# A change to a kernel

A Trainium2 kernel in Tile for eight cores. Each change is traced through the code before it is run; then its result is given, and at the end why.

## The inputs

From the reference program:

~~~python
kernel_name = 'mk_macaron_d1_jaxref_r8_4e8ae1'
~~~

The reference program's inputs, by name, type and shape, before any split over the cores:

~~~text
L0_attn_x: bfloat16 [4, 512, 128]
L0_attn_in_proj_w: bfloat16 [512, 128]
L0_attn_conv_w: bfloat16 [256, 1, 4]
L0_attn_conv_b: bfloat16 [256]
L0_attn_x_proj_w: bfloat16 [40, 256]
L0_attn_dt_proj_w: bfloat16 [256, 8]
L0_attn_dt_proj_b: bfloat16 [256]
L0_attn_A_log: bfloat16 [256, 16]
L0_attn_D: bfloat16 [256]
L0_attn_out_proj_w: bfloat16 [128, 256]
L0_ffn_gate_w: bfloat16 [8, 128]
L0_ffn_w1: bfloat16 [8, 512, 128]
L0_ffn_w2: bfloat16 [8, 128, 512]
L0_ffn_w3: bfloat16 [8, 512, 128]
~~~

## The kernel

This version passes the check below.

~~~python
from itertools import zip_longest
from concourse import mybir
import concourse.bass as bass
F32 = mybir.dt.float32
BF = mybir.dt.bfloat16
I32 = mybir.dt.int32
U32 = mybir.dt.uint32
AF = mybir.ActivationFunctionType
OP = mybir.AluOpType
AX = mybir.AxisListType
ET = mybir.EngineType
ALL8 = [list(range(8))]
def input_shard_spec():
    quarter = ("core_b", "hbm")
    return {
        "L0_attn_x": ("core_a", quarter, None),
        "L0_attn_A_log": (quarter, None),
        "L0_attn_dt_proj_w": (quarter, None),
        "L0_attn_dt_proj_b": (quarter,),
        "L0_attn_D": (quarter,),
    }
def weave(*gens):
    for _ in zip_longest(*gens):
        pass
def run(gen):
    for _ in gen:
        pass
def kernel(tc, ins, outs):
    nc = tc.nc
    ins = {k: v[(slice(None),) * len(v.shape)] for k, v in ins.items()}
    with tc.sbuf_pool(name="w", bufs=1) as wp, tc.sbuf_pool(name="a", bufs=1) as ap, \
            tc.sbuf_pool(name="d", bufs=3) as dp, tc.psum_pool(name="ps", bufs=1) as ps:
        with tc.manual_schedule(engines={ET.PE, ET.Activation, ET.DVE, ET.SP}):
            body(tc, nc, ins, outs, wp, ap, dp, ps)
def body(tc, nc, ins, outs, wp, ap, dp, ps):
    V, S, G, T = nc.vector, nc.scalar, nc.gpsimd, nc.tensor
    def pbank(tag="h", bufs=4, dt=F32, shape=(128, 512)):
        return ps.tile(list(shape), dt, name="ps_" + tag, tag=tag, bufs=bufs)
    def mbank(dt=F32, shape=(128, 512)):
        return pbank(tag="m", bufs=1, dt=dt, shape=shape)
    def ybank(shape=(128, 512)):
        return pbank(tag="y", bufs=1, shape=shape)
    def abank(shape=(128, 512)):
        return pbank(tag="acc", bufs=2, shape=shape)
    pool_ops = []
    def abank_bf(shape):
        return pbank(tag="acc", bufs=2, dt=BF, shape=shape)
    x_bf = ap.tile([128, 2, 128], BF, name="x_bf")
    gw = wp.tile([8, 128], BF, name="gw")
    w1T = wp.tile([128, 1, 4096], BF, name="w1T")
    w3T = wp.tile([128, 1, 4096], BF, name="w3T")
    w2T = wp.tile([128, 4, 1024], BF, name="w2T")
    w1f = ins["L0_ffn_w1"].rearrange("e f h -> (e f) h")
    w3f = ins["L0_ffn_w3"].rearrange("e f h -> (e f) h")
    w2f = ins["L0_ffn_w2"].rearrange("e h f -> (e h) f")
    alog = wp.tile([64, 16], BF, name="alog")
    ipn = wp.tile([128, 4, 128], BF, name="ipn")
    opn = wp.tile([128, 256], BF, name="opn")
    xpn = wp.tile([40, 256], BF, name="xpn")
    dtw = wp.tile([64, 8], BF, name="dtw")
    cw = wp.tile([128, 2, 4], BF, name="cw")
    vec = wp.tile([128, 2], BF, name="vec")
    vq = wp.tile([64, 2], BF, name="vq")
    def ld1(dst, src, a, b):
        nc.sync.dma_start_transpose(out=dst[:, :, a * 512:b * 512], in_=src[a * 512:b * 512])
    def ld2(a, b):
        nc.sync.dma_start_transpose(out=w2T[:, :, a * 128:b * 128], in_=w2f[a * 128:b * 128])
    nc.sync.dma_start(out=x_bf[:], in_=ins["L0_attn_x"].rearrange("b p c -> p b c"))
    nc.scalar.dma_start(out=gw[:], in_=ins["L0_ffn_gate_w"])
    S.preload_act_table_set("natural_log_exp_and_others")
    def loads():
        for d_, s_ in ((alog[:], ins["L0_attn_A_log"]), (ipn[:], ins["L0_attn_in_proj_w"].rearrange("(c p) h -> p c h", p=128)),
                       (cw[:], ins["L0_attn_conv_w"].rearrange("(c p) o k -> p c (o k)", p=128)),
                       (dtw[:], ins["L0_attn_dt_proj_w"]),
                       (xpn[:], ins["L0_attn_x_proj_w"]),
                       (opn[:], ins["L0_attn_out_proj_w"]),
                       (vec[:], ins["L0_attn_conv_b"].rearrange("(c p) -> p c", p=128)),
                       (vq[:, 0:1], ins["L0_attn_dt_proj_b"].rearrange("(p o) -> p o", o=1)),
                       (vq[:, 1:2], ins["L0_attn_D"].rearrange("(p o) -> p o", o=1))):
            nc.gpsimd.dma_start(out=d_, in_=s_)
        for a, b in ((0, 2), (2, 5), (5, 8)):
            ld1(w1T, w1f, a, b)
            ld1(w3T, w3f, a, b)
            ld2(a, b)
    hot = wp.tile([128, 512], BF, name="hot")
    V.memset(hot[:], 0.0)
    eps_t = wp.tile([128, 1], F32, name="eps_t")
    V.memset(eps_t[:], 1e-5)
    ones = wp.tile([128, 1], BF, name="ones")
    V.memset(ones[:], 1.0)
    onesf = wp.tile([128, 1], F32, name="onesf")
    V.memset(onesf[:], 1.0)
    pid_v = V.partition_id()
    g4 = V.snap((pid_v // 4) * 4)
    half = V.snap((pid_v // 2) % 2)
    oth = V.snap(1 - half)
    vhs = (half, oth)
    sub = V.snap((pid_v % 2) * 64)
    sbo = V.snap(64 - sub)
    subs = (sub, sbo)
    blocks = [[V.snap(hv * 128 + sv) for sv in subs] for hv in vhs]
    def x_own(j):
        return x_bf[:, j, :]
    idb = wp.tile([128, 128], BF, name="idb")
    idf = wp.tile([128, 128], F32, name="idf")
    G.affine_select(out=idf[:], in_=onesf[:].broadcast_to([128, 128]), compare_op=OP.is_equal, fill=0.0, base=0,
                    pattern=[[-1, 128]], channel_multiplier=1)
    V.tensor_copy(idb[:], idf[:])
    iota8 = wp.tile([128, 8], F32, name="iota8")
    G.iota(iota8[:], pattern=[[1, 8]], base=0, channel_multiplier=0, allow_small_or_imprecise_dtypes=True)
    def warm(src, n):
        wpst = ybank()
        for _ in range(n):
            T.matmul(wpst[:, 0:src.free_size()], hot[:, 0:128], src, start=True, stop=True)
    loads()
    def g_stats(xt, js, mv):
        st = dp.tile([128, 2, 6], F32, name="st", tag="st")
        for j in js:
            V.bn_stats(st[:, j, :], xt(j))
        yield
        for j in js:
            V.bn_aggr(mv[:, j, :], st[:, j, :])
        yield
    def g_rstd_dve(mv, r, js):
        jl = slice(js[0], js[-1] + 1)
        n = len(js)
        v = dp.tile([128, n, 1], F32, name="v", tag="v")
        V.tensor_scalar(v[:], mv[:, jl, 1:2], 1e-5, None, OP.add)
        yield
        yb = dp.tile([128, n, 1], I32, name="yb", tag="yb")
        V.tensor_scalar(yb[:], v[:].bitcast(I32), 1, None, OP.logical_shift_right)
        yield
        yi = dp.tile([128, n, 1], I32, name="yi", tag="yi")
        V.tensor_scalar(yi[:], yb[:], -1.0, 1597463007.0, OP.mult, OP.add)
        yield
        y = yi[:].bitcast(F32)
        for it in range(2):
            t1 = dp.tile([128, n, 1], F32, name="t1", tag="t1")
            V.scalar_tensor_tensor(t1[:], y, -0.5, y, OP.mult, OP.mult)
            yield
            t2 = dp.tile([128, n, 1], F32, name="t2", tag="t2")
            V.tensor_tensor(t2[:], t1[:], v[:], OP.mult)
            yield
            yn = r[:, jl, :] if it == 1 else dp.tile([128, n, 1], F32, name="yn", tag="yn")[:]
            V.scalar_tensor_tensor(yn, t2[:], 1.5, y, OP.add, OP.mult)
            y = yn
            yield
    def rstd_act(mv, r, js):
        jl = slice(js[0], js[-1] + 1)
        lv = dp.tile([128, len(js), 1], F32, name="lv", tag="lv")
        S.activation(lv[:], mv[:, jl, 1:2], AF.Ln, bias=eps_t[:])
        S.activation(r[:, jl, :], lv[:], AF.Exp, scale=-0.5)
    def apply_ln(out, xt, mv, r, j):
        V.tensor_scalar(out[:, j, :], xt(j), mv[:, j, 0:1], r[:, j, :], OP.subtract, OP.mult)
    class F:
        pass
    def ffn_state():
        f = F()
        f.mv = ap.tile([128, 2, 2], F32, name="mv", tag="mv", bufs=2)
        f.r = ap.tile([128, 2, 1], F32, name="r", tag="r", bufs=2)
        f.xn = ap.tile([128, 2, 128], F32, name="xn", tag="xn", bufs=2)
        f.xnT = ap.tile([128, 2, 128], BF, name="xnT", tag="xnT", bufs=2)
        f.xnTf = ap.tile([128, 2, 128], F32, name="xnTf", tag="xnTf", bufs=2)
        f.wt = ap.tile([128, 2, 8], BF, name="wt", tag="wt", bufs=2)
        return f
    def transp(f, js, gap):
        pt = mbank(shape=(128, 2, 128))
        for j in js:
            T.transpose(pt[:, j, :], f.xn[:, j, :], idf[:])
        for j in js:
            V.tensor_copy(f.xnT[:, j, :], pt[:, j, :])
        jl = slice(js[0], js[-1] + 1)
        V.tensor_copy(f.xnTf[:, jl, :], pt[:, jl, :])
        warm(hot[:, 0:128], gap)
    def g_gate(f, js):
        n = len(js)
        jl = slice(js[0], js[-1] + 1)
        sp = mbank(shape=(128, n, 8))
        for k, j in enumerate(js):
            T.matmul(sp[:, k, :], f.xnTf[:, j, :], gT[:], start=True, stop=True)
        def tl(name, shape, dt=F32):
            return dp.tile([128] + list(shape), dt, name=name, tag="g_" + name, bufs=2)
        s = sp
        yield
        top = tl("top", (n, 8))
        idx = tl("idx", (n, 8), U32)
        for k in range(n):
            V.max(top[:, k, :], s[:, k, :])
        yield
        for k in range(n):
            V.max_index(idx[:, k, :], top[:, k, :], s[:, k, :])
        SH = [128, n, 2, 8]
        tk = top[:, :, 0:2].unsqueeze(3).broadcast_to(SH)
        d = tl("d", (n, 2, 8))
        V.tensor_tensor(d[:], tk, top[:].unsqueeze(2).broadcast_to(SH), OP.subtract)
        yield
        ab = tl("ab", (n, 8))
        V.scalar_tensor_tensor(ab[:], top[:], -1.0, top[:], OP.mult, OP.max)
        th = tl("th", (n, 2, 8))
        S.activation(th[:], d[:], AF.Tanh, scale=0.5)
        yield
        idxf = tl("idxf", (n, 2))
        V.tensor_copy(idxf[:], idx[:, :, 0:2])
        fac = tl("fac", (n, 2, 8))
        V.tensor_tensor(fac[:], tk, ab[:].unsqueeze(2).broadcast_to(SH), OP.max)
        yield
        oh = tl("oh", (n, 2, 8))
        V.tensor_tensor(oh[:], iota8[:].unsqueeze(1).unsqueeze(1).broadcast_to(SH),
                        idxf[:].unsqueeze(3).broadcast_to(SH), OP.is_equal)
        keep = tl("keep", (n, 2, 8))
        V.scalar_tensor_tensor(keep[:], fac[:], 0.02, d[:], OP.mult, OP.is_ge)
        yield
        den = tl("den", (n, 2, 8))
        V.tensor_scalar(den[:], th[:], 1.0, -0.5, OP.add, OP.mult)
        V.memset(keep[:, :, 1, 0:1], 0.0)
        yield
        V.reciprocal(den[:], den[:])
        num = tl("num", (n, 2, 8))
        V.scalar_tensor_tensor(num[:], th[:], 1.0, keep[:], OP.subtract, OP.mult)
        yield
        ee = tl("ee", (n, 2, 8))
        V.tensor_tensor(ee[:], num[:], den[:], OP.mult)
        yield
        ssum = tl("ssum", (n, 2))
        V.tensor_reduce(ssum[:], ee[:], AX.X, OP.add)
        yield
        V.reciprocal(ssum[:], ssum[:])
        yield
        wk = tl("wk", (n, 2, 8))
        V.tensor_tensor(wk[:], oh[:], ssum[:].unsqueeze(3).broadcast_to(SH), OP.mult)
        yield
        V.tensor_tensor(f.wt[:, jl, :], wk[:, :, 0, :], wk[:, :, 1, :], OP.add)
        yield
    def unit_h1(f, e, j):
        h1 = pbank()
        for c in range(4):
            T.matmul(h1[:, c * 128:(c + 1) * 128], w1T[:, 0, e * 512 + c * 128:e * 512 + (c + 1) * 128],
                     f.xnT[:, j, :], start=True, stop=True)
        s1 = ap.tile([128, 512], BF, name="s1", tag="s1", bufs=16)
        S.activation(s1[:], h1[:], AF.Silu)
        return s1
    def unit_h3(e, rhs, s1, mode):
        h3 = pbank()
        for c in range(4):
            T.matmul(h3[:, c * 128:(c + 1) * 128], w3T[:, 0, e * 512 + c * 128:e * 512 + (c + 1) * 128],
                     rhs, start=True, stop=True)
        hh = ap.tile([128, 512], BF, name="hh", tag="hh", bufs=8)
        if mode != "D":
            t3 = dp.tile([128, 512], BF, name="t3", tag="t3", bufs=4)
            S.copy(t3[:], h3[:])
            if mode == "P":
                pool_ops.append(G.tensor_tensor(hh[:], t3[:], s1[:], OP.mult))
            else:
                V.tensor_tensor(hh[:], t3[:], s1[:], OP.mult)
        else:
            V.tensor_tensor(hh[:], h3[:], s1[:], OP.mult)
        return hh
    def unit_y(e, hh, y, start, stop):
        for c in range(4):
            T.matmul(y, hh[:, c * 128:(c + 1) * 128], w2T[:, c, e * 128:(e + 1) * 128],
                     start=start and c == 0, stop=stop and c == 3)
    idb4 = idb[:].unsqueeze(1).broadcast_to([128, 4, 128])
    vecf = wp.tile([128, 2], F32, name="vecf")
    vqf = wp.tile([64, 2], F32, name="vqf")
    cwo = wp.tile([128, 2, 4], BF, name="cwo")
    wcn = wp.tile([128, 2, 4, 128], BF, name="wcn")
    ipz = wp.tile([128, 1, 128], BF, name="ipz")
    idbr = wp.tile([128, 128], BF, name="idbr")
    xpp = wp.tile([40, 2, 2, 64], BF, name="xpp")
    wc = wp.tile([128, 2, 4, 128], BF, name="wc")
    wz = wp.tile([128, 64], BF, name="wz")
    opT = wp.tile([64, 4, 128], BF, name="opT")
    xpT = wp.tile([128, 2, 32], BF, name="xpT")
    wB = wp.tile([128, 2, 8, 16], BF, name="wB")
    wC = wp.tile([128, 2, 8, 16], BF, name="wC")
    dtwT = wp.tile([8, 64], BF, name="dtwT")
    wdt = wp.tile([128, 2, 64], BF, name="wdt")
    dD = wp.tile([64, 64], BF, name="dD")
    def g_prep():
        for a in range(2):
            V.tensor_copy(idbr[:, 64 * a:64 * a + 64], idb[:, bass.ds(subs[a], 64)])
        for c in range(2):
            V.tensor_copy(cwo[:, c:c + 1, :], cw[:, bass.ds(vhs[c], 1), :])
        yield
        for c in range(2):
            V.tensor_tensor(wcn[:, c], ipn[:, bass.ds(vhs[c], 1), :].broadcast_to([128, 4, 128]),
                            cwo[:, c, :].unsqueeze(2).broadcast_to([128, 4, 128]), OP.mult)
            warm(hot[:], 2)
            tp = pbank(shape=(128, 4, 128))
            for k in range(4):
                T.matmul(tp[:, k], wcn[:, c, k, :], idbr[:], start=True, stop=True)
            S.copy(wc[:, c], tp[:])
            yield
        V.tensor_copy(ipz[:], ipn[:, bass.ds(half + 2, 1), :])
        for c in range(2):
            for a in range(2):
                V.tensor_copy(xpp[:, c, a, :], xpn[:, bass.ds(blocks[c][a], 64)])
        warm(hot[:], 4)
        tz = pbank(shape=(128, 66))
        T.matmul(tz[:, 0:64], ipz[:, 0, :], idbr[:, 0:64], start=True, stop=True)
        T.matmul(tz[:, 64:66], idbr[:], vec[:], start=True, stop=True)
        tp = pbank(dt=BF, shape=(128, 512))
        T.transpose(tp[:8, 0:64], dtw[:], idb[:64, :64])
        for c in range(2):
            T.transpose(tp[:, 64 + c * 40:104 + c * 40], xpp[:, c].rearrange("p a f -> p (a f)"), idb[:40, :40])
        V.tensor_copy(wz[:], tz[:, 0:64])
        for c in range(2):
            V.tensor_copy(vecf[:, c:c + 1], tz[:, bass.ds(vhs[c] + 64, 1)])
        warm(hot[:], 4)
        V.tensor_copy(dtwT[:], tp[:8, 0:64])
        V.tensor_copy(xpT[:], tp[:, 64:144].rearrange("p (c f) -> p c f", c=2)[:, :, 8:40])
        yield
        wps2 = pbank(shape=(128, 2, 64))
        for c in range(2):
            T.matmul(wps2[:, c, :], xpp[0:8, c].rearrange("p a f -> p (a f)"), dtwT[:], start=True, stop=True)
        V.tensor_copy(wdt[:], wps2[:])
        V.tensor_copy(wB[:], xpT[:, :, 0:16].unsqueeze(2).broadcast_to([128, 2, 8, 16]))
        V.tensor_copy(wC[:], xpT[:, :, 16:32].unsqueeze(2).broadcast_to([128, 2, 8, 16]))
        V.tensor_copy(vqf[:], vq[:])
        yield
        tq = pbank(dt=BF, shape=(64, 4, 128))
        for r in range(4):
            T.transpose(tq[:, r], opn[:, r * 64:(r + 1) * 64], idb[:])
        V.tensor_copy(opT[:], tq[:])
        V.tensor_scalar(dD[:], idb[:64, :64], vqf[:, 1:2], None, OP.mult)
        warm(hot[:], 5)
        yield
    f = ffn_state()
    An = wp.tile([64, 16], F32, name="An")
    gT = wp.tile([128, 8], F32, name="gT")
    gps = mbank(dt=BF, shape=(128, 8))
    Ab = wp.tile([64, 16], BF, name="Ab")
    warm(hot[:], 5)
    T.transpose(gps[:], gw[:], idb[:8, :8])
    warm(hot[:], 3)
    for j in range(2):
        run(g_stats(x_own, (j,), f.mv))
        if j:
            V.tensor_copy(gT[:], gps[:])
        rstd_act(f.mv, f.r, (j,))
    S.activation(An[:], alog[:], AF.Exp)
    S.preload_act_table_set("silu_and_others")
    for j in range(2):
        apply_ln(f.xn, x_own, f.mv, f.r, j)
    transp(f, (0, 1), 2)
    V.tensor_scalar(Ab[:], An[:], -1.0, None, OP.mult)
    R = wp.tile([64, 8, 8, 16], BF, name="R")
    RA = wp.tile([64, 8, 8, 16], BF, name="RA")
    E0 = wp.tile([128, 120], BF, name="E0")
    ygs = [ap.tile([64, 8, 128], BF, name="ygs%d" % j) for j in range(2)]
    def select(dst, src):
        G.affine_select(out=dst[:].rearrange("p i a s -> p (i a) s"), in_=src, compare_op=OP.is_equal, fill=0.0,
                        base=0, pattern=[[-1, 64], [0, 16]], channel_multiplier=1)
    def consts_a():
        select(R, ones[:64].unsqueeze(1).broadcast_to([64, 64, 16]))
    def consts_b():
        select(RA, Ab[:].unsqueeze(1).broadcast_to([64, 64, 16]))
    def consts_c():
        G.affine_select(out=E0[:], in_=ones[:].broadcast_to([128, 120]), compare_op=OP.is_ge, fill=0.0, base=16 * 56,
                        pattern=[[-16, 120]], channel_multiplier=1)
        G.affine_select(out=E0[:], in_=E0[:], compare_op=OP.is_ge, fill=0.0, base=15 - 16 * 56,
                        pattern=[[16, 120]], channel_multiplier=-1)
        for j in range(2):
            G.memset(ygs[j][:], 0.0)
    consts_a()
    def g_ffn(f, js, resid, out, order, modes, side_steps, batched, early=0, mid=None, on_done=None, lag=3):
        xs = ap.tile([128, 2, 8, 128], BF, name="xs", tag="xs")
        ready = set()
        st = {"gate": False, "n": 0}
        def g_scale_x(j, q):
            wps = pbank(shape=(128, 4, 128))
            for k in range(4):
                T.matmul(wps[:, k, :], f.wt[:, j, 4 * q + k:4 * q + k + 1].broadcast_to([128, 128]), idb[:],
                         start=True, stop=True)
            V.tensor_tensor(xs[:, j, 4 * q:4 * q + 4, :], wps[:], f.xnT[:, j:j + 1, :].broadcast_to([128, 4, 128]), OP.mult)
            ready.add((j, q))
            yield
        def g_chain():
            yield from g_gate(f, js)
            st["gate"] = True
            yield
            for j in js:
                for q in range(2):
                    if (j, q) not in batched:
                        yield from g_scale_x(j, q)
            if mid is not None:
                while st["n"] < 10:
                    yield
                yield from mid
        chain = g_chain()
        sides = [chain]
        s1, tick, todo = {}, 0, []
        ybanks, ycount = {}, {}
        accs, left = {}, {j: sum(4 if (j, q) in batched else 16 for q in range(2)) for j in js}
        full = dict(left)
        outq = []
        def step_side(n):
            for _ in range(n):
                if sides and next(sides[0], "end") == "end":
                    sides.pop(0)
        def acc_mm(j, a, b):
            if j not in accs:
                accs[j] = abank((128, 128))
            T.matmul(accs[j][:], a, b, start=left[j] == full[j], stop=left[j] == 1)
            left[j] -= 1
            if left[j] == 0:
                V.tensor_tensor(out[:, j, :], accs[j][:], resid(j), OP.add)
                outq.append(j)
                if on_done is not None:
                    sides.append(on_done(j, st))
        def do_y(e, j, hh):
            key = (j, e // 4)
            if key not in batched:
                for c in range(4):
                    acc_mm(j, hh[:, c * 128:(c + 1) * 128], w2T[:, c, e * 128:(e + 1) * 128])
                return
            if key not in ybanks:
                ybanks[key] = ybank((128, 4, 128)) if len(ybanks) % 2 == 0 else mbank(shape=(128, 4, 128))
            unit_y(e, hh, ybanks[key][:, e % 4], True, True)
            ycount[key] = ycount.get(key, 0) + 1
            if ycount[key] == 4:
                todo.append((tick + 1, lambda: do_scale(key)))
        def do_scale(key):
            j, q = key
            while not st["gate"]:
                next(chain)
            sc = ap.tile([128, 4, 128], BF, name="sc", tag="sc", bufs=3)
            V.tensor_tensor(sc[:], ybanks[key][:], f.wt[:, j, 4 * q:4 * q + 4].unsqueeze(2).broadcast_to([128, 4, 128]), OP.mult)
            todo.append((tick + 2, lambda: do_acc(j, sc)))
        def do_acc(j, sc):
            for k in range(4):
                acc_mm(j, idb[:], sc[:, k, :])
        def service():
            for it in sorted([i for i in todo if i[0] <= tick], key=lambda i: i[0]):
                todo.remove(it)
                it[1]()
        for kind, unit in order:
            if kind == "h":
                s1[unit] = unit_h1(f, *unit)
                if st["n"] == 0:
                    step_side(early)
                    yield None
                continue
            tick += 1
            if kind == "g":
                e, j = unit
                mode = modes[st["n"]]
                st["n"] += 1
                rhs = f.xnT[:, j, :]
                if (j, e // 4) not in batched:
                    while (j, e // 4) not in ready:
                        next(chain)
                    rhs = xs[:, j, e, :]
                hh = unit_h3(e, rhs, s1[e, j], mode)
                todo.append((tick + (lag + 2 if mode == "P" else lag), lambda e=e, j=j, hh=hh: do_y(e, j, hh)))
            service()
            step_side(side_steps)
            yield None
            while outq:
                yield outq.pop(0)
        while todo:
            tick += 1
            service()
            for g_ in list(sides):
                if next(g_, "end") == "end":
                    sides.remove(g_)
            while outq:
                yield outq.pop(0)
        st["n"] = 99
        while sides:
            for g_ in list(sides):
                if next(g_, "end") == "end":
                    sides.remove(g_)
    x1 = ap.tile([128, 2, 128], F32, name="x1")
    def ahead(units, look):
        o = [("h", u_) for u_ in units[:look]]
        for n, u_ in enumerate(units):
            if n + look < len(units):
                o.append(("h", units[n + look]))
            o.append(("g", u_))
        return o
    U = [(0, 0), (1, 0), (0, 1), (1, 1), (2, 0), (3, 0), (4, 0), (2, 1), (3, 1), (5, 0), (6, 0), (7, 0),
         (4, 1), (5, 1), (6, 1), (7, 1)]
    order1 = ahead(U[:4], 4)
    for a, b in ((4, 9), (9, 16)):
        order1 += [("h", U[a]), ("h", U[a + 1]), ("w", 0), ("h", U[a + 2]), ("w", 0), ("h", U[a + 3])]
        order1 += ahead(U[a:b], 4)[4:]
    xn2 = ap.tile([128, 2, 128], BF, name="xn2")
    mine = ap.tile([128, 2, 128], BF, name="mine")
    every = ap.tile([128, 2, 8, 128], BF, name="every")
    mv2 = ap.tile([128, 2, 2], F32, name="mv2")
    r2 = ap.tile([128, 2, 1], F32, name="r2")
    def exchange(dst, src, after=None):
        with tc.collective(replica_groups=ALL8, shared_outs=[dst], sems=1) as cc:
            n_ = cc.remote_dma_broadcast_einops(dst, src, remote_sem=cc.sems[0], repeat="R p f -> S p R f")
            cc.wait_inc(cc.sems[0], n_, acquire=[dst])
            if after is not None:
                after()
    def g_ln2(j, st):
        while st["n"] < 16:
            yield
        if j == 0:
            S.preload_act_table_set("natural_log_exp_and_others")
        yield from g_stats(lambda q: x1[:, q, :], (j,), mv2)
        rstd_act(mv2, r2, (j,))
        if j == 1:
            S.preload_act_table_set("silu_and_others")
        yield
        yield
        apply_ln(xn2, lambda q: x1[:, q, :], mv2, r2, j)
        warm(hot[:], 3)
        yield
        pt2 = pbank(dt=BF, shape=(128, 128))
        T.transpose(pt2[:], xn2[:, j, :], idb[:])
        V.tensor_copy(mine[:, j], pt2[:])
        yield
        exchange(every[:, j], mine[:, j, :])
        if j == 1:
            consts_b()
            consts_c()
        yield
    u = [ap.tile([128, 2, 512], BF, name="u%d" % j) for j in range(2)]
    sz = [ap.tile([64, 512], BF, name="sz%d" % j) for j in range(2)]
    dt_ = [ap.tile([64, 512], BF, name="dt%d" % j) for j in range(2)]
    dtu = [ap.tile([64, 512], BF, name="dtu%d" % j) for j in range(2)]
    Br = [ap.tile([128, 512], BF, name="Br%d" % j) for j in range(2)]
    Cr = [ap.tile([128, 512], BF, name="Cr%d" % j) for j in range(2)]
    x2 = ap.tile([128, 2, 128], F32, name="x2")
    x3 = ap.tile([128, 2, 128], BF, name="x3")
    yall = [ap.tile([64, 8, 128], BF, name="yall%d" % j) for j in range(2)]
    yo = [ap.tile([64, 4, 128], BF, name="yo%d" % j) for j in range(2)]
    yps = {}
    def conv(J, c):
        up = pbank()
        xj = every[:, J].rearrange("p r t -> p (r t)")
        for k in (3, 2, 1, 0):
            T.matmul(up[:, 3 - k:512], wc[:, c, k, :], xj[:, bass.ds(col0, 509 + k)], start=(k == 3), stop=(k == 0))
        S.activation(u[J][:, c, :], up[:], AF.Silu, bias=vecf[:, c:c + 1])
    def gate_z(J):
        zp = pbank(shape=(64, 512))
        T.matmul(zp[:], wz[:], every[:, J].rearrange("p r t -> p (r t)")[:, bass.ds(col0, 512)], start=True, stop=True)
        S.activation(sz[J][:], zp[:], AF.Silu)
    banks = {}
    def pre_proj(J):
        bk = (pbank(shape=(64, 512)), pbank(), (ybank, mbank)[J](shape=(128, 512)))
        banks[J] = bk
        for q, w_ in enumerate((wdt, wB, wC)):
            for c in range(2):
                wq = w_[:, c] if q == 0 else w_[:, c].rearrange("p a b -> p (a b)")
                T.matmul(bk[q][:], wq, u[J][:, c, :], start=(c == 0), stop=(c == 1))
        S.activation(dt_[J][:], bk[0][:], AF.Softplus, bias=vqf[:, 0:1])
    def pre_rest(J):
        V.tensor_copy(Br[J][:], banks[J][1][:])
        if J == 0:
            V.tensor_tensor(dtu[J][:], dt_[J][:], u[J][0:64, 0, :], OP.mult)
        V.tensor_copy(Cr[J][:], banks[J][2][:])
        if J == 1:
            V.tensor_tensor(dtu[J][:], dt_[J][:], u[J][0:64, 0, :], OP.mult)
    def yp_start(J):
        yps[J] = abank((64, 512))
        T.matmul(yps[J][:], dD[:], u[J][0:64, 0, :], start=True, stop=False)
    dBs, hss, dAs, pend, nmm = {}, {}, {}, [], {0: 0, 1: 0}
    ON_POOL = (1, 4, 9, 12, 14)
    def front(k):
        J, i = k // 8, k % 8
        p1, p2 = pbank(), pbank()
        for p_, w_, x_ in ((p1, RA, dt_), (p2, R, dtu)):
            T.matmul(p_[:], w_[:, i].rearrange("p a b -> p (a b)"), x_[J][:], start=True, stop=True)
        dAs[k] = dp.tile([128, 512], F32, name="dA", tag="dA", bufs=8)
        dBs[k] = dp.tile([128, 512], BF, name="dB", tag="dB", bufs=8)
        S.activation(dAs[k][:], p1[:], AF.Exp)
        if k < 2:
            V.tensor_tensor(dBs[k][:], p2[:], Br[J][:], OP.mult)
        else:
            dx = dp.tile([128, 512], BF, name="dx", tag="dx", bufs=6)
            S.copy(dx[:], p2[:])
            G.tensor_tensor(dBs[k][:], dx[:], Br[J][:], OP.mult)
    def hc(k, slot):
        hC = dp.tile([128, 512], BF, name="hC", tag="hC", bufs=6)
        eng, lag = (G, 3) if k in ON_POOL else (V, 1)
        eng.tensor_tensor(hC[:], hss[k][:], Cr[k // 8][:], OP.mult)
        pend.append((slot + lag, k, hC))
    def e0(it):
        pend.remove(it)
        J, i = it[1] // 8, it[1] % 8
        if J not in yps:
            yp_start(J)
        nmm[J] += 1
        T.matmul(yps[J][:], E0[:, 56 - 8 * i:120 - 8 * i], it[2][:], start=False, stop=(nmm[J] == 8))
    def g_back(k, slot):
        hss[k] = dp.tile([128, 512], BF, name="hs", tag="hs", bufs=6)
        V.tensor_tensor_scan(hss[k][:], dAs[k][:], dBs[k][:], 0.0, OP.mult, OP.add)
        yield
        if k % 8:
            hc(k - 1, slot)
            yield
        if k % 8 == 7:
            hc(k, slot)
            for it in [q for q in pend if q[1] // 8 == k // 8]:
                e0(it)
        for it in [q for q in pend if q[0] <= slot]:
            e0(it)
    def finish_half(J):
        assert nmm[J] == 8
        V.tensor_tensor(ygs[J][:, bass.ds(g4, 4), :], yps[J][:].rearrange("p (h t) -> p h t", h=4),
                        sz[J][:].rearrange("p (h t) -> p h t", h=4), OP.mult)
        with tc.collective(replica_groups=ALL8, shared_outs=[yall[J][:]], sems=1) as cc:
            n_ = cc.remote_dma_broadcast_einops(yall[J][:], ygs[J][:], remote_sem=cc.sems[0], rearrange="R p S f -> S p R f")
            cc.wait_inc(cc.sems[0], n_, acquire=[yall[J][:]])
    f2 = ffn_state()
    fin = ap.tile([128, 2, 8, 128], BF, name="fin")
    def store(j):
        for g in range(2):
            nc.sync.dma_start(out=outs[0][2 * g + j].rearrange("(q p) c -> p q c", p=128), in_=fin[:, j, 4 * g:4 * g + 4, :])
    def g_second(j):
        V.tensor_copy(yo[j][:], yall[j][:, bass.ds(g4, 4), :])
        op_ = pbank(shape=(128, 128))
        for r in range(4):
            T.matmul(op_[:], yo[j][:, r], opT[:, r, :], start=(r == 0), stop=(r == 3))
        yield
        V.tensor_tensor(x2[:, j, :], op_[:], x1[:, j, :], OP.add)
        xv = lambda q: x2[:, q, :]
        yield from g_stats(xv, (j,), f2.mv)
        if j == 0:
            rstd_act(f2.mv, f2.r, (j,))
            S.preload_act_table_set("silu_and_others")
        else:
            yield from g_rstd_dve(f2.mv, f2.r, (j,))
        yield
        apply_ln(f2.xn, xv, f2.mv, f2.r, j)
        yield
        transp(f2, (j,), 1)
        yield
        for q in g_ffn(f2, (j,), xv, x3, ahead([(e, j) for e in range(8)], 3), ("APAPAADD", "DPDAPDAD")[j], 2, ((j, 0),), 2):
            if q is not None:
                exchange(fin[:, j], x3[:, j, :], lambda: store(j))
            yield
    with tc.manual_schedule(engines={ET.Pool}):
        for q in g_ffn(f, (0, 1), x_own, x1, order1, "DADADPDPDPDPDADD", 2, ((0, 0), (1, 0)), 1, None, g_ln2):
            pass
        run(g_prep())
        pid_t = T.partition_id()
        col0 = T.snap((pid_t // 4) * 512)
        conv(0, 0)
        gate_z(0)
        conv(0, 1)
        gate_z(1)
        conv(1, 0)
        conv(1, 1)
        for J in range(2):
            pre_proj(J)
        S.preload_act_table_set("natural_log_exp_and_others")
        pre_rest(0)
        yp_start(0)
        nf, second = 0, iter(())
        for slot in range(17):
            while nf < 16 and nf <= slot + 3:
                front(nf)
                nf += 1
                if nf == 2:
                    pre_rest(1)
            if slot < 9:
                warm(hot[:], 1)
            if slot >= 1:
                for _ in g_back(slot - 1, slot):
                    if slot >= 11:
                        next(second, None)
            if slot == 8:
                finish_half(0)
                second = g_second(0)
        finish_half(1)
        for _ in range(14):
            next(second, None)
        third = g_second(1)
        weave(second, third)
~~~

## The check

Each version is built for the chip and then run in the instruction-level simulator with its race detector on. The run must end, and the outputs must be finite and agree with the reference within bounds. A version can fail by a data race, a semaphore race, a deadlock, NaN or inf, wrong values, a read of memory that it has not written, or a refusal by the build. The simulator fills memory that was never written with NaN and refuses most reads of bytes that still belong to an earlier tile. Tile gives a tile its slot at its first write; tiles of one tag take their slots in the order in which the code first writes them, while other ready work may be reordered; a deadlock over slots is found when the kernel is built.

## Change 1, to the kernel above

~~~diff
--- before.py
+++ after.py
@@ -276,26 +276,30 @@
     dtwT = wp.tile([8, 64], BF, name="dtwT")
     wdt = wp.tile([128, 2, 64], BF, name="wdt")
     dD = wp.tile([64, 64], BF, name="dD")
+    def prep_pool():
+        pid_g = G.partition_id()
+        hv = G.snap((pid_g // 2) % 2)
+        hvs = (hv, G.snap(1 - hv))
+        sg = G.snap((pid_g % 2) * 64)
+        sgs = (sg, G.snap(64 - sg))
+        for c in range(2):
+            G.tensor_copy(cwo[:, c:c + 1, :], cw[:, bass.ds(hvs[c], 1), :])
+        for a in range(2):
+            G.tensor_copy(idbr[:, 64 * a:64 * a + 64], idb[:, bass.ds(sgs[a], 64)])
+        for c in range(2):
+            G.tensor_tensor(wcn[:, c], ipn[:, bass.ds(hvs[c], 1), :].broadcast_to([128, 4, 128]),
+                            cwo[:, c, :].unsqueeze(2).broadcast_to([128, 4, 128]), OP.mult)
+        G.tensor_copy(ipz[:], ipn[:, bass.ds(G.snap(hv + 2), 1), :])
+        for c in range(2):
+            for a in range(2):
+                G.tensor_copy(xpp[:, c, a, :], xpn[:, bass.ds(G.snap(hvs[c] * 128 + sgs[a]), 64)])
     def g_prep():
-        for a in range(2):
-            V.tensor_copy(idbr[:, 64 * a:64 * a + 64], idb[:, bass.ds(subs[a], 64)])
         for c in range(2):
-            V.tensor_copy(cwo[:, c:c + 1, :], cw[:, bass.ds(vhs[c], 1), :])
-        yield
-        for c in range(2):
-            V.tensor_tensor(wcn[:, c], ipn[:, bass.ds(vhs[c], 1), :].broadcast_to([128, 4, 128]),
-                            cwo[:, c, :].unsqueeze(2).broadcast_to([128, 4, 128]), OP.mult)
-            warm(hot[:], 2)
             tp = pbank(shape=(128, 4, 128))
             for k in range(4):
                 T.matmul(tp[:, k], wcn[:, c, k, :], idbr[:], start=True, stop=True)
             S.copy(wc[:, c], tp[:])
             yield
-        V.tensor_copy(ipz[:], ipn[:, bass.ds(half + 2, 1), :])
-        for c in range(2):
-            for a in range(2):
-                V.tensor_copy(xpp[:, c, a, :], xpn[:, bass.ds(blocks[c][a], 64)])
-        warm(hot[:], 4)
         tz = pbank(shape=(128, 66))
         T.matmul(tz[:, 0:64], ipz[:, 0, :], idbr[:, 0:64], start=True, stop=True)
         T.matmul(tz[:, 64:66], idbr[:], vec[:], start=True, stop=True)
@@ -306,7 +310,6 @@
         V.tensor_copy(wz[:], tz[:, 0:64])
         for c in range(2):
             V.tensor_copy(vecf[:, c:c + 1], tz[:, bass.ds(vhs[c] + 64, 1)])
-        warm(hot[:], 4)
         V.tensor_copy(dtwT[:], tp[:8, 0:64])
         V.tensor_copy(xpT[:], tp[:, 64:144].rearrange("p (c f) -> p c f", c=2)[:, :, 8:40])
         yield
@@ -362,6 +365,7 @@
                         pattern=[[16, 120]], channel_multiplier=-1)
         for j in range(2):
             G.memset(ygs[j][:], 0.0)
+    prep_pool()
     consts_a()
     def g_ffn(f, js, resid, out, order, modes, side_steps, batched, early=0, mid=None, on_done=None, lag=3):
         xs = ap.tile([128, 2, 8, 128], BF, name="xs", tag="xs")
@@ -384,7 +388,7 @@
                     if (j, q) not in batched:
                         yield from g_scale_x(j, q)
             if mid is not None:
-                while st["n"] < 10:
+                while st["n"] < 4:
                     yield
                 yield from mid
         chain = g_chain()
@@ -514,8 +518,12 @@
         T.transpose(pt2[:], xn2[:, j, :], idb[:])
         V.tensor_copy(mine[:, j], pt2[:])
         yield
-        exchange(every[:, j], mine[:, j, :])
         if j == 1:
+            with tc.collective(replica_groups=ALL8, shared_outs=[every[:]], sems=2) as cc:
+                ns = [cc.remote_dma_broadcast_einops(every[:, q], mine[:, q, :], remote_sem=cc.sems[q],
+                                                     repeat="R p f -> S p R f") for q in range(2)]
+                for q in range(2):
+                    cc.wait_inc(cc.sems[q], ns[q], acquire=[every[:, q]])
             consts_b()
             consts_c()
         yield
@@ -636,9 +644,9 @@
                 exchange(fin[:, j], x3[:, j, :], lambda: store(j))
             yield
     with tc.manual_schedule(engines={ET.Pool}):
-        for q in g_ffn(f, (0, 1), x_own, x1, order1, "DADADPDPDPDPDADD", 2, ((0, 0), (1, 0)), 1, None, g_ln2):
+        for q in g_ffn(f, (0, 1), x_own, x1, order1, "DADADPDPDPDPDADD", 2, ((0, 0), (1, 0)), 1, g_prep(), g_ln2):
             pass
-        run(g_prep())
+        warm(hot[:], 4)
         pid_t = T.partition_id()
         col0 = T.snap((pid_t // 4) * 512)
         conv(0, 0)
~~~

### Trace

1. The diff, hunk by hunk.
 a. New `prep_pool` on Pool writes `cwo`, `idbr`, `wcn`, `ipz` and `xpp` from `cw`, `idb`, `ipn` and `xpn`, with Pool registers.
 b. `g_prep` loses those DVE writes, its first yield, `warm(hot[:], 2)` and two `warm(hot[:], 4)`. It keeps four "h"-tag groups and the final `warm(hot[:], 5)`.
 c. `prep_pool()` is called before `consts_a()`.
 d. The gate of `mid` in `g_chain` goes from `st["n"] < 10` to `st["n"] < 4`.
 e. In `g_ln2` the two exchanges become one collective at j == 1, with two semaphores, on `every` and `mine`.
 f. The first `g_ffn` gets `mid=g_prep()`. `run(g_prep())` becomes `warm(hot[:], 4)`, tag "y".

2. Hunk a: are the operands legal on Pool? Every operand is an SBUF tile (`wp.tile`). The Trainium skill's PSUM page bars GpSimd from PSUM, and none is touched. Dynamic offsets: hv is 0 or 1, so `cw[:, ds(hvs[c], 1)]` stays in 2. `hv + 2` is 2 or 3, inside the 4 of `ipn`. hvs*128 + sgs is at most 192, and 192 + 64 = 256 fits `xpn`. `idb` at 0 or 64 plus 64 fits 128. The values equal the removed DVE ones: the same half/oth and sub/sbo. Legal.

3. Hunk a: who wrote the sources? `loads()` is called before `prep_pool()` and fills `cw`, `ipn` and `xpn`. `idb` comes from `V.tensor_copy(idb[:], idf[:])`, also earlier. `wcn` reads `cwo`, which an earlier Pool op wrote on the same partitions. The destination tiles are created above the def. Closed.

4. Hunk c: can Pool at this place hold up something that prep itself needs? Its inputs are DMA loads and `idb`, and `idb` depends only on the early `affine_select` and a DVE copy. None needs later PE work. Pool's later "P" products wait behind prep, which costs only time.

5. Hunks d and f move `g_prep` into the middle of the first `g_ffn`. Which shared PSUM slots does it take? The "h" tiles `tp`, `tz`, `tp`, `wps2` and `tq` are each consumed within one segment before the yield, as are those of `unit_h1` and `unit_h3`. At most two are open at once in four slots. No stall there.

6. The other tag is "y". `warm` does `wpst = ybank()`, and `ybank` is `bufs=1`. In `g_ffn`, `ybanks[key] = ybank((128, 4, 128)) if len(ybanks) % 2 == 0 else mbank(...)` also takes the one "y" slot, and holds it over four separate `unit_y` calls until `do_scale` reads it. Question: does `warm(hot[:], 5)` now fall between the first `unit_y` and that read?

7. Ticks of `order1`. It starts h U0..U3, then g U0..U3 with units (e,j) = (0,0),(1,0),(0,1),(1,1). Modes begin D,A,D,A,D,P,D,P,D; lag is 3, or 5 for P.
 - tick 1: g(0,0), y due at 4.
 - tick 2: g(1,0), due 5.
 - tick 3: g(0,1), due 6.
 - tick 4: g(1,1), due 7, n = 4. Service runs `do_y(0, 0)`: `ybanks` is empty, so key (0,0) takes the "y" slot.
 - tick 5 (w): do_y(1,0). tick 6 (w): do_y(0,1), so key (1,0) takes the "m" slot.
 - tick 7: g(2,0), D, due 10; do_y(1,1) is served.
 - tick 8: g(3,0), mode index 5 = P, due 13.
 - tick 9: g(4,0), D, due 12.
 - tick 10: g(2,1), P, due 15; do_y(2,0) is served.
 - tick 11: g(3,1), D, due 14.
 - tick 12 (w): do_y(4,0) into "acc". tick 13 (w): do_y(3,0), so ycount is 4 and `do_scale` is due at 14.
 - tick 14: g(5,0) makes n = 10; service runs `do_scale((0,0))`, the only read of that "y" tile.
 So the "y" slot is owned from tick 4 to the DVE read issued at tick 14.

8. Steps of the chain. `g_gate` yields 13 times (after sp, max, d, th, fac, keep, den, num, ee, ssum, its reciprocal, wk, wt). The gate flag gives yield 14, and `g_scale_x` for (0,1) and (1,1) gives 15 and 16. Step 17 meets `while st["n"] < 4`, which is false once n is 4, and enters `g_prep`. Its segments are 17 (c=0), 18 (c=1), 19 (tz, tp), 20 (wps2), 21 (tq, dD, `warm(hot[:], 5)`).

9. When is step 21 taken? `early` is 1, and four h units come while n is 0: 4 steps. Each tick adds `side_steps` = 2: after tick 1, 6; tick 4, 12; tick 6, 16; tick 7, 18; tick 8, 20; tick 9, 22. No pull by `while (j, e // 4) not in ready` adds any, since (0,1) is ready at step 15, in tick 6, before g(4,0) in tick 9. Step 21 is in tick 9, inside the 4 to 14 span.

10. What follows on PE? PE is under `manual_schedule`, so it keeps the code order: `unit_y` of e=0 and e=1, then the five warm matmuls into a new "y" tile (tick 9), then `unit_y` of e=2 (tick 10) and e=3 (tick 13). The warm tile gets its slot at its first write, which needs the release of the old tile. That release needs the `V.tensor_tensor(sc[:], ybanks[key][:], ...)` of `do_scale`, which reads the columns that e=2 and e=3 write. Those matmuls stand behind the warm on PE. The cycle is closed, with no data or timing in it.

11. Could the old threshold have met this as well? With `< 10`, n becomes 10 only in tick 14, where `service()` with `do_scale((0,0))` precedes `step_side`. Any warm issued afterwards waits on a reader whose matmuls are all ahead of it. The threshold was what kept the two uses of "y" apart.

12. Hunk e: `mine[:, 0]` is written in the j=0 side and still intact at j=1, since `mine` has its own j halves. Each broadcast has its own semaphore and count, `cc.sems[q]` with `ns[q]`, and each wait acquires its half of `every`. The readers `conv` and `gate_z` come after `g_ffn`. No mixing of increments appears.

13. Hunk f: `warm(hot[:], 4)` after `g_ffn` takes "y" when the sides and `todo` are drained, so the earlier tile has had its read. `wc`, `wz` and the rest are written before `conv`. Harmless.

14. Weighing: the Pool move and the merged collective close. The lowered gate places `warm(hot[:], 5)` in tick 9 while `ybanks[(0, 0)]` owns the only "y" slot, and PE's fixed order makes the wait circular. This is certain on every schedule and is met at build, before any run. Forecast: a deadlock over the "y" slot.

Verdict before the run: it deadlocks (chance of passing: 3 in 100).

### Result

The version deadlocked.

~~~text
concourse.bass_interp.DeadlockException: Deadlock detected!
Tile ps_y_498 (needed by I-499, InstMatmult from kernel.py::114) is waiting for a slot of tag 'y' of pool 'ps' (bufs=1); all of that tag's slots are held by ps_y_368.
If the tiles on a line above must be live at the same time, raise bufs= for their tag or give some of them another tag.
Core 0, ins I-500, InstMatmult from kernel.py::114 deadlocked waiting for instruction I-499, InstMatmult from kernel.py::114 to start in instruction I-500
Core 0, ins I-501, InstMatmult from kernel.py::114 deadlocked waiting for instruction I-500, InstMatmult from kernel.py::114 to start in instruction I-501
Core 0, ins I-505, InstMatmult from kernel.py::245 deadlocked waiting for instruction I-503, InstMatmult from kernel.py::114 to start in instruction I-505
Core 0, ins I-506, InstMatmult from kernel.py::245 deadlocked waiting for instruction I-505, InstMatmult from kernel.py::245 to start in instruction I-506
Core 0, ins I-507, InstMatmult from kernel.py::245 deadlocked waiting for instruction I-505, InstMatmult from kernel.py::245 to start in instruction I-507
Core 0, ins I-508, InstMatmult from kernel.py::245 deadlocked waiting for instruction I-507, InstMatmult from kernels/tile_own_d
~~~

## Trying a fix

Steps 9 and 10 found this fault. Tile ps_y_498 is the bank of `warm(hot[:], 5)`, I-499 its first matmul; ps_y_368 is likely `ybanks[(0, 0)]`. The message is cut. The repair tried here keeps warm's "y" bank out of `g_prep`, leaving the gate at 4.

~~~diff
--- before.py
+++ after.py
@@ -327,5 +327,4 @@
         V.tensor_copy(opT[:], tq[:])
         V.tensor_scalar(dD[:], idb[:64, :64], vqf[:, 1:2], None, OP.mult)
-        warm(hot[:], 5)
         yield
     f = ffn_state()
~~~

No "y" tile is then opened between tick 4 and the read in tick 14. The warms of `g_ln2` wait for n = 16, so they follow that read. The dropped matmuls fed nothing. The other tiles of `g_prep` are "h" banks, each read in its own segment. What the deadlock may have hidden is the merged collective with two semaphores, or the dynamic Pool copies; both look sound in the code, so a pass is likely. Chance of passing: 90 in 100.

The patched version passed the check.

The run confirms that the deadlock is gone and that no second fault showed on any core; it was not a run on a chip. The patch cures the fault and adds no order. It gives up the five warm matmuls at the end of `g_prep`; they could instead join `warm(hot[:], 4)` after the first `g_ffn`. The merged collective and the Pool copies passed only together with the rest, so neither is proven alone.

## Why change 1 failed

The deciding rule comes from the code and the check: with `bufs=1`, a new "y" tile gets its slot at its first write, after the last read of the old tile, and PE keeps code order under `manual_schedule`. Before the change the first `g_ffn` had `mid=None`, and `run(g_prep())` stood after it, when both batched banks had been read. No gate value played a part there.

On a chip. The build stops while the instructions are being ordered, so no program exists and nothing reaches a chip.

The trace in hindsight. Steps 7 to 10 decided the case, and their counts hold on recount: 13 yields in `g_gate`, step 21 in tick 9, `do_scale` in tick 14.

Step 11 is false: "The threshold was what kept the two uses of "y" apart". In the passing kernel the first `g_ffn` has `mid=None`, so `< 10` guarded nothing. Lowering the gate to 4 mattered only together with `mid=g_prep()`.

The patched version keeps the Pool move and the merged collective, and the simulator accepts both there.

To carry over. When a generator is moved into a loop that already holds all slots of a tag across several ticks (here one, with `bufs=1`), count the tick of each helper in it that opens a tile of the same tag, including filler such as `warm`. If the holder's last read needs work that stands behind the new tile's first write in a fixed engine order, the wait is circular.
